# Row-maximum score pass reworked to compute two heads at once in the two halves of the PE rows, with wider head stacks, regrouped loads and a new unit schedule

A Trainium2 kernel in raw Bass, reviewed for correctness before it was run.

## The reference

~~~python
import numpy as np
import jax
import jax.numpy as jnp
def _softmax(x, axis=-1):
    return jax.nn.softmax(x, axis=axis)
def _gelu(x):
    return jax.nn.gelu(x, approximate=True)
def _silu(x):
    return jax.nn.silu(x)
def _sigmoid(x):
    return jax.nn.sigmoid(x)
def _layernorm(x, axis=-1, eps=1e-05):
    m = jnp.mean(x, axis=axis, keepdims=True)
    v = jnp.var(x, axis=axis, keepdims=True)
    return (x - m) / jnp.sqrt(v + eps)
def _scatter_add(tgt, idx, src, axis=0):
    return tgt.at[idx].add(src)
def _segment_sum(src, seg, n):
    return jax.ops.segment_sum(src, seg, n)
kernel_name = 'mk_seq_postln_d1_jaxref_r4_5de41b'
def setup_inputs(seed: int=0):
    np.random.seed(seed)
    _w = jnp.asarray
    def _L0_attn_setup():
        import jax, jax.numpy as jnp
        import numpy as np
        B, S, D, H = (2, 512, 256, 16)
        HD = D // H
        LN_EPS = 1e-05
        key = jax.random.key(seed)
        ks = jax.random.split(key, 8)
        inv = 1.0 / np.sqrt(D)
        return {'embedded': jax.random.normal(ks[0], (B, S, D), dtype=jnp.float32), 'Wq': jax.random.normal(ks[1], (D, D), dtype=jnp.float32) * inv, 'bq': jax.random.normal(ks[2], (D,), dtype=jnp.float32) * 0.01, 'Wk': jax.random.normal(ks[3], (D, D), dtype=jnp.float32) * inv, 'bk': jax.random.normal(ks[4], (D,), dtype=jnp.float32) * 0.01, 'Wv': jax.random.normal(ks[5], (D, D), dtype=jnp.float32) * inv, 'bv': jax.random.normal(ks[6], (D,), dtype=jnp.float32) * 0.01, 'gamma': jnp.ones((D,), dtype=jnp.float32), 'beta': jnp.zeros((D,), dtype=jnp.float32)}
    _L0_attn_in = _L0_attn_setup()
    def _L0_ffn_setup():
        import jax, jax.numpy as jnp
        import numpy as np
        D_IN, D_HID = (256, 1024)
        def _ternary(key, shape):
            return jax.random.randint(key, shape, -1, 2).astype(jnp.float32)
        def _tlin(x, w, s):
            return jnp.einsum('bsi,oi->bso', x, w) * s
        key = jax.random.key(seed)
        ks = jax.random.split(key, 12)
        inv = lambda fan: 1.0 / np.sqrt(fan).astype(np.float32)
        return {'x': jax.random.normal(ks[0], (4, 512, D_IN), dtype=jnp.float32), 'w1_w': _ternary(ks[1], (D_HID, D_IN)), 'w1_s': jax.random.uniform(ks[2], (D_HID,), dtype=jnp.float32) * inv(D_IN), 'w2_w': _ternary(ks[3], (D_HID, D_IN)), 'w2_s': jax.random.uniform(ks[4], (D_HID,), dtype=jnp.float32) * inv(D_IN), 'h1_w': _ternary(ks[5], (D_HID, D_HID)), 'h1_s': jax.random.uniform(ks[6], (D_HID,), dtype=jnp.float32) * inv(D_HID), 'h2_w': _ternary(ks[7], (D_HID, D_HID)), 'h2_s': jax.random.uniform(ks[8], (D_HID,), dtype=jnp.float32) * inv(D_HID), 'w3_w': _ternary(ks[9], (D_IN, D_HID)), 'w3_s': jax.random.uniform(ks[10], (D_IN,), dtype=jnp.float32) * inv(D_HID)}
    _L0_ffn_in = _L0_ffn_setup()
    _d = {'L0_attn_embedded': _L0_attn_in['embedded'], 'L0_attn_Wq': _L0_attn_in['Wq'], 'L0_attn_bq': _L0_attn_in['bq'], 'L0_attn_Wk': _L0_attn_in['Wk'], 'L0_attn_bk': _L0_attn_in['bk'], 'L0_attn_Wv': _L0_attn_in['Wv'], 'L0_attn_bv': _L0_attn_in['bv'], 'L0_attn_gamma': _L0_attn_in['gamma'], 'L0_attn_beta': _L0_attn_in['beta'], 'L0_ffn_w1_w': _L0_ffn_in['w1_w'], 'L0_ffn_w1_s': _L0_ffn_in['w1_s'], 'L0_ffn_w2_w': _L0_ffn_in['w2_w'], 'L0_ffn_w2_s': _L0_ffn_in['w2_s'], 'L0_ffn_h1_w': _L0_ffn_in['h1_w'], 'L0_ffn_h1_s': _L0_ffn_in['h1_s'], 'L0_ffn_h2_w': _L0_ffn_in['h2_w'], 'L0_ffn_h2_s': _L0_ffn_in['h2_s'], 'L0_ffn_w3_w': _L0_ffn_in['w3_w'], 'L0_ffn_w3_s': _L0_ffn_in['w3_s']}
    _x0 = _d['L0_attn_embedded']
    _d['L0_attn_embedded'] = jax.random.normal(jax.random.fold_in(jax.random.key(seed), 1), (8, 512, 256), dtype=_x0.dtype)
    del _x0
    return _d
def reference(L0_attn_embedded, L0_attn_Wq, L0_attn_bq, L0_attn_Wk, L0_attn_bk, L0_attn_Wv, L0_attn_bv, L0_attn_gamma, L0_attn_beta, L0_ffn_w1_w, L0_ffn_w1_s, L0_ffn_w2_w, L0_ffn_w2_s, L0_ffn_h1_w, L0_ffn_h1_s, L0_ffn_h2_w, L0_ffn_h2_s, L0_ffn_w3_w, L0_ffn_w3_s):
    def _L0_attn_ref(embedded, Wq, bq, Wk, bk, Wv, bv, gamma, beta):
        import jax, jax.numpy as jnp
        import numpy as np
        B, S, D, H = (2, 512, 256, 16)
        HD = D // H
        LN_EPS = 1e-05
        b, s, d = embedded.shape
        q = embedded @ Wq.T + bq
        k = embedded @ Wk.T + bk
        v = embedded @ Wv.T + bv
        q = q.reshape(b, s, H, HD).transpose(0, 2, 1, 3)
        k = k.reshape(b, s, H, HD).transpose(0, 2, 1, 3)
        v = v.reshape(b, s, H, HD).transpose(0, 2, 1, 3)
        qk = jnp.einsum('bhqd,bhkd->bhqk', q, k)
        qk = jnp.where(jnp.isnan(qk), -jnp.inf, qk)
        qk = qk / jnp.float32(np.sqrt(s))
        p = jax.nn.softmax(qk, axis=-1)
        p = jnp.where(jnp.isnan(p), 0.0, p)
        v = jnp.where(jnp.isnan(v), 0.0, v)
        mask = jnp.triu(jnp.ones((s, s), dtype=p.dtype), k=0)
        p = p * mask
        z = jnp.einsum('bhqk,bhkd->bhqd', p, v)
        z = z.reshape(b, s, d)
        x = embedded + z
        mu = jnp.mean(x, axis=-1, keepdims=True)
        var = jnp.mean(jnp.square(x - mu), axis=-1, keepdims=True)
        out = (x - mu) * jax.lax.rsqrt(var + LN_EPS) * gamma + beta
        return out
    def _L0_ffn_ref(x, w1_w, w1_s, w2_w, w2_s, h1_w, h1_s, h2_w, h2_s, w3_w, w3_s):
        import jax, jax.numpy as jnp
        import numpy as np
        D_IN, D_HID = (256, 1024)
        def _ternary(key, shape):
            return jax.random.randint(key, shape, -1, 2).astype(jnp.float32)
        def _tlin(x, w, s):
            return jnp.einsum('bsi,oi->bso', x, w) * s
        h = jax.nn.silu(_tlin(x, w1_w, w1_s)) * _tlin(x, w2_w, w2_s)
        h = jax.nn.gelu(_tlin(h, h1_w, h1_s), approximate=False)
        h = jax.nn.gelu(_tlin(h, h2_w, h2_s), approximate=False)
        return _tlin(h, w3_w, w3_s)
    x = L0_attn_embedded
    x = _layernorm(x + _L0_attn_ref(x, L0_attn_Wq, L0_attn_bq, L0_attn_Wk, L0_attn_bk, L0_attn_Wv, L0_attn_bv, L0_attn_gamma, L0_attn_beta), axis=-1)
    x = _layernorm(x + _L0_ffn_ref(x, L0_ffn_w1_w, L0_ffn_w1_s, L0_ffn_w2_w, L0_ffn_w2_s, L0_ffn_h1_w, L0_ffn_h1_s, L0_ffn_h2_w, L0_ffn_h2_s, L0_ffn_w3_w, L0_ffn_w3_s), axis=-1)
    return x
_drawn_inputs = setup_inputs
def setup_inputs(seed=0):
    import zlib
    import numpy as np
    out = dict(_drawn_inputs(seed))
    spreads = {'L0_attn_gamma': (1.0, 0.2), 'L0_attn_beta': (0.0, 0.1)}
    factors = {'L0_attn_Wq': 8.0,
     'L0_attn_bq': 8.0,
     'L0_attn_Wk': 8.0,
     'L0_attn_bk': 64.0,
     'L0_attn_Wv': 3.527,
     'L0_attn_bv': 25.341,
     'L0_ffn_w1_w': 8.0,
     'L0_ffn_w1_s': 8.0,
     'L0_ffn_w2_w': 8.0,
     'L0_ffn_w2_s': 8.0,
     'L0_ffn_h1_w': 8.0,
     'L0_ffn_h1_s': 8.0,
     'L0_ffn_h2_w': 8.0,
     'L0_ffn_h2_s': 8.0,
     'L0_ffn_w3_w': 8.0,
     'L0_ffn_w3_s': 8.0}
    for name, (base, spread) in spreads.items():
        noise = np.random.default_rng([zlib.crc32(name.encode()), seed]).standard_normal(out[name].shape)
        drawn = base * np.exp(spread * noise) if base else spread * noise
        out[name] = jnp.asarray(drawn.astype(out[name].dtype))
    for name, factor in factors.items():
        out[name] = (out[name] * factor).astype(out[name].dtype)
    return out
~~~

## The kernel before

This version passed the check below.

Parts that the change does not touch are left out, as marked.

~~~python
from contextlib import ExitStack
import concourse.bass as bass
from concourse import mybir
F32 = mybir.dt.float32
F32R = mybir.dt.float32r
I32 = mybir.dt.int32
ALU = mybir.AluOpType
ACT = mybir.ActivationFunctionType
AX = mybir.AxisListType
P = 128
B, S, D = 8, 512, 256
H, HD = 16, 16
DH = 1024
QT = S // P
DT = D // P
HT = DH // P
QUAD = 4
NQUAD = H // QUAD
SPLIT = 4 * HD
ROWS = SPLIT + 2
VW = HD + 1
VX = 288
EPS = 1e-5
PIECE = 1024
BEHIND = 2
STAGES = 6
SCALE = 1.0 / float(S) ** 0.5
RSQRT_SEED = float(0x5F3759DF)
TINY = 1e-30
NEWTON = 3
STEPS = NQUAD * QT
RING = 4
LAG = 2
X_AT = 5
MAXES = H * QT // 2
SAFE_SQUARES = 1e34
PAIRS = 2 * H
X2_CUT = 3 * P
KB = 1024
def build_program(nc, x, xT, wqT, wkT, wvT, bqk, bv, gamma, beta, w1T, w2T, h1T, h2T, scales,
                  w3T, s3, ident, out):
    base = (nc.sbuf_base + 63) // 64 * 64
    top = [base]
    def place(name, shape, dt, at=None):
        size = 4
        for n in shape[1:]:
            size *= n
        where = top[0] if at is None else at
        if at is None:
            top[0] += (size + 31) // 32 * 32
        return nc.alloc_sbuf_tensor_at(name, shape, dt, offset=where)
    def both(name, shape, at=None):
        rounded = place(name, shape, F32R, at)
        return rounded, rounded[:].bitcast(F32)
    W1 = place("w1", [P, DT, DH], F32R)
    W2 = place("w2", [P, DT, DH], F32R)
# ... lines 57 to 59 left out
    WQ = place("wq", [P, DT, D], F32)
    WK = place("wk", [P, DT, D], F32)
    WV = place("wv", [P, DT, D], F32)
    A = top[0]
    hidA_hi, hidA_hif = both("hidA_hi", [P, HT, S])
    hidA_full = place("hidA_full", [P, HT, S], F32, top[0])
    hidA_lo, hidA_lof = both("hidA_lo", [P, HT, S])
    Z = place("z", [P, QT, D], F32, A)
    XB = place("x_plus_beta", [P, QT, D], F32, A + 4 * KB)
    PM = place("diag_probs", [P, 2, QUAD, P], F32, A + 24 * KB)
    QKlo, QKlo_f = both("qk_lo", [P, 2 * DT, S], A + 8 * KB)
    QKf = place("qk_full", [P, 2 * DT, S], F32, A + 16 * KB)
    QKhi, QKhi_f = both("qk_hi", [P, 2 * DT, S], A + 24 * KB)
    C = top[0]
    hidC_hi, hidC_hif = both("hidC_hi", [P, HT, S])
    hidC_full = place("hidC_full", [P, HT, S], F32, top[0])
    hidC_lo, hidC_lof = both("hidC_lo", [P, HT, S])
    X2hi, X2hif = both("x2T_hi", [P, DT, S], C)
    X2lo, X2lof = both("x2T_lo", [P, DT, S], C + 4 * KB)
    SIL = place("gate", [P, 2, S], F32, C + 8 * KB)
    PT = place("probsT", [P, RING, QUAD, S], F32, C)
    SQ = place("qk_squares", [P, 2 * DT, S], F32, C + 24 * KB)
    RAW = [place(f"raw_weights{n}", [P, PIECE], F32, at) for n, at in enumerate(
        (C, C + 4 * KB, C + 8 * KB, C + 12 * KB, A, A + 4 * KB))]
    ABS = place("raw_weights_lost", [P, 2, PIECE], F32, C + 16 * KB)
    XT = place("xT_sb", [P, DT, S], F32)
    ZB = place("z_blocks", [P, HD, 2 * HD], F32)
    ST, ST_f = both("stacks", [ROWS, 2, QUAD, 2, S])
    VXT = place("v_ones", [P, QT, VX], F32)
    X = place("x_tok", [P, QT, D], F32)
    Vm = place("v_negative", [P, QT, D], F32, top[0])
    T1 = place("scaled_y", [P, QT, D], F32, top[0])
    OUT = place("out_tok", [P, QT, D], F32)
    GAM = place("gamma_b", [P, D], F32)
    BET = place("beta_b", [P, D], F32)
    BV = place("bv_b", [P, D], F32)
    S3 = place("s3_b", [P, D], F32)
    ID = place("ident_sb", [P, P], F32)
    MASK = place("mask", [P, P], F32)
    ONE = place("ones_col", [P, 32], F32)
    WB = place("w_chunk", [P, 2, S], F32)
    BQK = place("bqk", [P, 2 * DT], F32)
    SC = place("scales", [P, 4, HT], F32)
    NEGM = place("neg_max", [P, 2, P], F32)
    MROW, MROW_f = both("max_rows", [MAXES, 2, 2, P])
    QSUM = place("qk_square_sums", [P, 2 * DT], F32)
    QSUM1 = place("qk_square_sum", [P, 1], F32)
    TABLE = place("table_loads", [P, 2], F32)
    GRANT = place("guard_skipped", [P, STEPS + 1], F32)
    REC = place("rec", [P, HD], F32)
    STAT = place("stats", [P, QT, 6], F32)
    MV = place("mean_var", [P, QT, 2], F32)
    NV = place("neg_half_var", [P, QT], F32)
    NY = place("rstd", [P, QT], F32)
    NY_i = NY[:].bitcast(I32)
    NT = place("newton_tmp", [P, QT], F32)
    LOST = place("lost", [P, 32], F32)
    LOST1 = place("lost_row", [P, 1], F32)
    ONESF = place("ones_f", [P, 1], F32)
    FLAG = place("inexact", [1, 1], I32)
    BOUNDED = place("scores_bounded", [1, 1], I32)
    assert top[0] <= nc.sbuf_usable_end, top[0] - nc.sbuf_usable_end
    qk_rows = nc.dram_tensor("qk_rows", [4, D, 2, S], F32, kind="Internal").ap()
    max_rows = nc.dram_tensor("max_rows_d", [2, H * QT * P], F32, kind="Internal").ap()
    with ExitStack() as ctx:
        PS = ctx.enter_context(nc.psum_tensor("PS", [P, 8, 512], F32))
        def sem(name):
            return ctx.enter_context(nc.semaphore(name))
# ... lines 128 to 142 left out
        v_taken, v_step, v_ready = sem("v_taken"), sem("v_step"), sem("v_ready")
        scored = sem("scored")
        maxed = sem("maxed")
        max_turned = sem("max_turned")
        max_hi_done, max_split = sem("max_hi_done"), sem("max_split")
        scoredT = sem("scoredT")
        exp_done = sem("exp_done")
        probs_ready = sem("probs_ready")
# ... lines 151 to 164 left out
        def per_batch(engine, body):
            body(0, True, False)
            with engine.Fori(1, B - 1) as b:
                body(b, False, False)
            body(B - 1, False, True)
        def after(engine, s, b, n, count):
            value = n * b + count
            if isinstance(value, int) and value <= 0:
                return
            engine.wait_ge(s, value)
        LOADS_S, LOADS_T = 16, 32
        IN_PER_BATCH = 2 * LOADS_S + 2 * LOADS_T
        def after_stack(engine, b, group, transposed):
            had = (2 * LOADS_S + (group // 2) * LOADS_T + LOADS_T) if transposed else (group // 2 + 1) * LOADS_S
            after(engine, stack_in[group % 2], b, IN_PER_BATCH, had)
        def pairs_beside(layer, m, half):
            n = ((layer - 2) * HT + m) * 2 + half
            return [n + 1] * (n + 1 < PAIRS) if n else [0, 1]
        TURNS = {(3, 0, 0): 0, (3, HT - 1, 1): 1}
        def bank1(m, which):
            return 4 + (2 * m + 2 + which) % 4
        def bank23(m):
            return 4 + (m + 2) % 4
        def bank_qk(n):
            return (6, 7, 0, 1)[n]
        START_BANKS = (0, 2, 6)
        CHUNKS = 2 * HT + 2 * 2 * HT + QT * 4
        def x2_part(part):
            if part == 0:
                return PS[:, 4:4 + DT, 0:X2_CUT], slice(0, X2_CUT)
            return PS[:, 6, 0:DT * P].rearrange("p (c s) -> p c s", c=DT), slice(X2_CUT, S)
        PIECES = [(src, w, k, PIECE // w.shape[2])
                  for src, w in ((w1T, W1), (w2T, W2), (h1T, G1), (h2T, G2), (w3T, W3))
                  for k in range(0, w.shape[1], PIECE // w.shape[2])]
        N_CONSTS = 6
        @block.sync
        def _(sp):
            sp.dma_start(XT[:], xT[0:D, :].rearrange("(t p) s -> p t s", p=P)).then_inc(xT_in, 16)
            sp.dma_start(WK[:], wkT.rearrange("(t p) m -> p t m", p=P)).then_inc(qk_w_in, 16)
            sp.dma_start(WV[:], wvT.rearrange("(t p) m -> p t m", p=P)).then_inc(v_w_in, 16)
            sp.dma_start(SC[:], scales.rearrange("p (n t) -> p n t", n=4)).then_inc(consts_in, 16)
            sp.dma_start(BV[:], bv.rearrange("(a d) -> a d", a=1).to_broadcast([P, D])).then_inc(consts_in, 16)
            sp.dma_start(ID[:], ident).then_inc(consts_in, 16)
            for t, src in ((GAM, gamma), (BET, beta), (S3, s3)):
                sp.dma_start(t[:], src.rearrange("(a d) -> a d", a=1).to_broadcast([P, D])).then_inc(consts_in, 16)
            def load_stacks(b, group, transposed):
                n, back = 2 * H, 2 * QUAD * (group - 1)
                if group >= 2:
                    after(sp, scoredT if transposed else scored, b, n, back)
                else:
                    after(sp, scored if transposed else scoredT, b, n, back + n - (0 if transposed else n))
                if group == 0 and not transposed:
                    after(sp, rows_stored, b, 8 * 16, 8 * 16)
                rows = qk_rows.rearrange("r (d h) a s -> (r d) h a s", d=HD)
                sp.dma_start(ST_f[0:SPLIT, group % 2, :, :, :],
                             rows[:, group * QUAD:(group + 1) * QUAD, :, :]).then_inc(stack_in[group % 2], 16)
                if transposed:
                    if group % 2 == 0:
                        after(sp, max_stored, b, 32, 16 * (group // 2 + 1))
                    sp.dma_start(ST_f[SPLIT:ROWS, group % 2, :, 0, :],
                                 max_rows[:, group * QUAD * S:(group + 1) * QUAD * S].rearrange(
                                     "r (h s) -> r h s", h=QUAD)).then_inc(stack_in[group % 2], 16)
            def store_rows(b):
                for part, done, products in ((QKhi_f, qk_biased, ((0, 1), (0, 2))), (QKlo_f, qk_split, ((2, 3), (1, 3)))):
                    for a in range(2):
                        after(sp, done, b, 2 * DT, (a + 1) * DT)
# ... lines 231 to 243 left out
            def start_attention(b):
                store_max(b, 0)
                load_stacks(b, 0, True)
                store_max(b, 1)
            def feed_forward(b, last, general):
                def hidden(src, m):
                    return lambda c: (src.rearrange("(k p) m -> p k m", p=P)[:, 4 * c:4 * c + 4, m * P:(m + 1) * P], (4, P))
                def head_group(g):
                    if not last:
                        load_stacks(b + 1, g, False)
                if not general:
                    if not last:
                        for g in range(NQUAD):
                            load_stacks(b + 1, g, False)
                        start_attention(b + 1)
                    return
# ... lines 260 to 363 left out
        def _(act):
# ... lines 365 to 394 left out
            def body(b, first, last):
# ... lines 396 to 418 left out
                for layer, full in ((2, hidC_full), (3, hidA_full)):
                    for m in range(HT):
                        after(act, ffn23, b, 2 * HT, (layer - 2) * HT + m + 1)
                        nc.scalar.activation(full[:, m, :], PS[:, bank23(m), :], ACT.Gelu,
                                             scale=SC[:, layer, m:m + 1]).then_inc(gelu_done, 1)
                if not last:
                    nc.scalar.activation(TABLE[:, 1:2], ONESF[:], ACT.Exp)
# ... lines 426 to 435 left out
            act.wait_ge(consts_in, 16 * N_CONSTS)
            for n in range(len(PIECES) + BEHIND):
                if n < len(PIECES):
                    round_piece(n)
                if n >= BEHIND:
                    sum_lost(n - BEHIND)
                if 0 <= n - BEHIND < len(PIECES) - STAGES:
                    act.wait_ge(lost_summed, n - BEHIND + 1)
                    load_piece(n - BEHIND + STAGES)
            act.wait_ge(lost_summed, len(PIECES))
            per_batch(act, body)
        @block.vector
        def _(dve):
            nc.vector.memset(ONESF[:], 1.0).then_inc(consts_set, 1)
            nc.vector.memset(ST_f[SPLIT:ROWS, :, :, 1, :], 1.0).then_inc(consts_set, 1)
            nc.vector.memset(VXT[:], 1.0).then_inc(consts_set, 1)
            nc.vector.memset(NEGM[:], 0.0).then_inc(consts_set, 1)
            def take_v(b):
                after(dve, v_proj, b, QT, QT)
                after(dve, pv_done, b, STEPS, 0)
                nc.vector.tensor_tensor(
                    v_part(slice(0, QT)),
                    PS[:, 2:4, :].rearrange("p a (t h e) -> p (a t) h e", t=2, e=HD),
                    BV[:].rearrange("p (a h e) -> p a h e", a=1, e=HD).to_broadcast([P, QT, H, HD]),
                    ALU.add).then_inc(v_taken, 1)
            def v_part(t):
                return VXT[:, t, 0:H * VW].rearrange("p t (h e) -> p t h e", e=VW)[:, :, :, 0:HD]
            def guard_v(b, t):
                after(dve, v_taken, b, 1, 1)
                if t == 0:
                    after(dve, out_stored, b, 16, -16)
                v, negative = v_part(slice(t, t + 1)), Vm[:, t:t + 1, :].rearrange("p t (h e) -> p t h e", e=HD)
                nc.vector.tensor_scalar(negative, v, 0.0, None, ALU.min).then_inc(v_step, 1)
                after(dve, v_step, b, QT, t + 1)
                nc.vector.scalar_tensor_tensor(out=v, in0=v, scalar=0.0, in1=negative,
                                               op0=ALU.max, op1=ALU.add).then_inc(v_ready, 1)
            def row_max(b, pair, bank=None):
                h, half = divmod(pair, 2)
                bank = 2 * half if bank is None else bank
                after(dve, scored, b, PAIRS, pair + 1)
                at = h % (H // 2) * QT + 2 * half
                nc.vector.tensor_reduce(NEGM[:, h // (H // 2), at:at + 2],
                                        PS[:, bank:bank + 2, :], AX.X, ALU.max,
                                        negate=True).then_inc(maxed, 1)
            def sum_squares(b):
                after(dve, squared, b, 2 * DT, 2 * DT)
                nc.vector.tensor_reduce(QSUM1[:], QSUM[:], AX.X, ALU.add).then_inc(squares_summed, 1)
            def split_max(b, half):
                after(dve, max_turned, b, 2, half + 1)
                after(dve, max_stored, b, 32, 0)
                nc.vector.tensor_copy(MROW[:, half, 0, :], PS[0:MAXES, 0, 0:P]).then_inc(max_hi_done, 1)
                if half == 0:
                    nc.vector.tensor_scalar(BOUNDED[:], PS[0:1, 0, P:P + 1], SAFE_SQUARES, None,
                                            ALU.is_le).then_inc(range_known, 1)
                after(dve, max_hi_done, b, 2, half + 1)
                nc.vector.tensor_tensor(MROW[:, half, 1, :], PS[0:MAXES, 0, 0:P], MROW_f[:, half, 0, :],
                                        ALU.subtract).then_inc(max_split, 1)
            def guard(b, s, bounded):
                if bounded:
                    after(dve, exp_done, b, 2 * STEPS, 2 * s + 2)
                    nc.vector.memset(GRANT[:, s:s + 1], 0.0).then_inc(probs_ready, 2)
                    return
                for pair in range(2):
                    after(dve, exp_done, b, 2 * STEPS, 2 * s + pair + 1)
                    p = PT[:, s % RING, 2 * pair:2 * pair + 2, :]
                    nc.vector.tensor_scalar(p, p, 0.0, None, ALU.max).then_inc(probs_ready, 1)
            def take_z(b, g):
                after(dve, pv_done, b, STEPS, QT * (g + 1))
                nc.vector.transpose(ZB[:], PS[:, 4 + g % 2, :].rearrange("p (r c) -> p c r", c=HD)).then_inc(zT_taken, 1)
                after(dve, zT_taken, b, NQUAD, g + 1)
                nc.vector.tensor_scalar(REC[:].rearrange("p (c e) -> p c e", e=1), ZB[:, :, HD:HD + 1], TINY, None,
                                        ALU.max).then_inc(rec_done, 1)
                after(dve, rec_done, b, 2 * NQUAD, 2 * g + 1)
                nc.vector.reciprocal(REC[:], REC[:]).then_inc(rec_done, 1)
                after(dve, rec_done, b, 2 * NQUAD, 2 * g + 2)
                nc.vector.tensor_tensor(
                    Z[:, g, :].rearrange("p (c e) -> p c e", e=HD), ZB[:, :, 0:HD],
                    REC[:].rearrange("p (c e) -> p c e", e=1).to_broadcast([P, HD, HD]), ALU.mult).then_inc(z_taken, 1)
            def rstd(tiles, step, b, n, count, meanwhile=None):
                done = [count]
                y, nv, t = NY[:, tiles], NV[:, tiles], NT[:, tiles]
                one = tiles.stop - tiles.start == 1
                def then(ins, wait=True):
                    done[0] += 1
                    ins.then_inc(step, 1)
                    if wait:
                        after(dve, step, b, n, done[0])
# ... lines 523 to 542 left out
            N_NORM = 2 + RS1
            N_TILE = 2 * N_NORM + 3
            N12 = QT * N_TILE
            def norm_steps(b, count):
                n = [count]
                def then(ins, wait=True):
                    n[0] += 1
                    ins.then_inc(norm_step, 1)
                    if wait:
                        after(dve, norm_step, b, N12, n[0])
                return n, then
            def statistics(src, t, b, n, then, meanwhile=None):
                then(nc.vector.bn_stats(STAT[:, t, :], src[:, t, :]))
                nc.vector.memset(NT[:, t:t + 1], 0.0)
# ... lines 557 to 582 left out
            N_LAST = 3 * QT + RS
            def add_y(b, tiles, back=0):
                for t in tiles:
                    if t == 0:
# ... lines 587 to 627 left out
            def body(b, first, last):
# ... lines 629 to 631 left out
                with dve.If(bounded):
                    attention(b, first, True)
                with dve.Else():
                    attention(b, first, False)
                split_x2(b)
                if not last:
                    take_v(b + 1)
                for m in range(HT):
                    after(dve, gate_done, b, HT, m + 1)
                    after(dve, ffn1, b, 2 * HT, 2 * m + 2)
                    if m == 0 and not last:
                        after(dve, qk_split, b, 2 * DT, 4 * DT)
                    if m == 4 and not last:
                        sum_squares(b + 1)
                        after(dve, rows_stored, b, 8 * 16, 16 * 16)
                    nc.vector.scalar_tensor_tensor(out=hidA_full[:, m, :], in0=PS[:, bank1(m, 1), :],
                                                   scalar=SC[:, 1, m:m + 1], in1=SIL[:, m % 2, :],
                                                   op0=ALU.mult, op1=ALU.mult).then_inc(up_done, 1)
                    after(dve, up_done, b, HT, m + 1)
                    nc.vector.tensor_copy(hidA_hi[:, m, :], hidA_full[:, m, :]).then_inc(hi_done, 1)
                for layer, full, hi in ((2, hidC_full, hidC_hi), (3, hidA_full, hidA_hi)):
                    for m in range(HT):
                        if not last:
                            for half in range(2):
                                if (layer, m, half) in TURNS:
                                    split_max(b + 1, TURNS[layer, m, half])
                                for pair in pairs_beside(layer, m, half):
                                    row_max(b + 1, pair)
                        after(dve, gelu_done, b, 2 * HT, (layer - 2) * HT + m + 1)
                        nc.vector.tensor_copy(hi[:, m, :], full[:, m, :]).then_inc(hi_done, 1)
                        if not last and layer == 2 and m < QT:
                            guard_v(b + 1, m)
                add_y(b, range(QT - 1))
                if last:
                    last_norm(B)
            dve.wait_ge(consts_in, 16 * N_CONSTS)
            dve.wait_ge(consts_set, 4)
            take_v(0)
            for t in range(QT):
                guard_v(0, t)
            sum_squares(0)
            for half in range(2):
                for pair in range(half * H, half * H + H):
                    row_max(0, pair, START_BANKS[pair % 3])
                split_max(0, half)
            dve.wait_ge(lost_summed, len(PIECES))
            nc.vector.tensor_reduce(LOST1[:], LOST[:, 0:len(PIECES)], AX.X, ALU.add).then_inc(lost_row_summed, 1)
            dve.wait_ge(lost_all_summed, 1)
            nc.vector.tensor_scalar(FLAG[:], PS[0:1, 7, 0:1], 0.0, None, ALU.not_equal).then_inc(flag_set, 1)
            per_batch(dve, body)
        @block.tensor
        def _(pe):
            def project(b, parts):
                after(pe, xT_in, b, 16, 16)
                for n in parts:
# ... lines 687 to 691 left out
                    for k in range(DT):
                        ins = nc.tensor.matmul(PS[:, bank_qk(n), :], w[:, k, c * P:(c + 1) * P], XT[:, k, :],
                                               start=(k == 0), stop=(k == DT - 1))
                    ins.then_inc(qk_proj, 1)
            def project_v(b, tiles):
                if isinstance(b, int) and b == 0:
                    pe.wait_ge(v_w_in, 16)
                for t in tiles:
                    for k in range(DT):
                        ins = nc.tensor.matmul(PS[:, 2 + t // 2, t % 2 * D:(t % 2 + 1) * D],
                                               XT[:, k, t * P:(t + 1) * P], WV[:, k, :],
                                               start=(k == 0), stop=(k == DT - 1))
                    ins.then_inc(v_proj, 1)
            def row_scores(b, pair, behind_turn=False, banks=(0, 2)):
                h, half = divmod(pair, 2)
                if h % QUAD == 0 and half == 0:
                    after_stack(pe, b, h // QUAD, False)
                if pair == 0:
                    after(pe, qk_biased, b, 2 * DT, 2 * DT)
                elif pair == 1:
                    after(pe, v_taken, b, 1, 1)
                elif pair >= len(banks):
                    after(pe, maxed, b, PAIRS, pair - len(banks) + 1)
                if behind_turn:
                    after(pe, max_split, b, 2, 1)
                for n, qt in enumerate((2 * half, 2 * half + 1)):
                    ins = nc.tensor.matmul(PS[:, banks[pair % len(banks)] + n, :],
                                           ST[0:SPLIT, (h // QUAD) % 2, h % QUAD, 0, qt * P:(qt + 1) * P],
                                           ST[0:SPLIT, (h // QUAD) % 2, h % QUAD, 1, :],
                                           start=True, stop=True)
                ins.then_inc(scored, 1)
            def keep_warm(bank, products):
                for _ in range(products):
                    nc.tensor.matmul(PS[:, bank, :], W1[:, 0, 0:P], W1[:, 0, 0:512], start=True, stop=True)
            def turn_max(b, half, pairs):
                after(pe, maxed, b, PAIRS, pairs)
                if half == 0:
                    after(pe, squares_summed, b, 1, 1)
                    nc.tensor.matmul(PS[0:1, 0, P:P + 1], QSUM1[:], ONESF[:], start=True, stop=True)
                nc.tensor.transpose(PS[:, 0, 0:P], NEGM[:, half, :], ID[:]).then_inc(max_turned, 1)
            def scores_T(b, s):
                g, kt = divmod(s, QT)
                if kt == 0:
                    after_stack(pe, b, g, True)
                for pair in range(2):
                    if s:
                        after(pe, exp_done, b, 2 * STEPS, 2 * s + pair - 1)
                    else:
                        after(pe, max_split, b, 2, 2)
                        after(pe, maxed, b, PAIRS, PAIRS)
                    for j in (2 * pair, 2 * pair + 1):
                        ins = nc.tensor.matmul(PS[:, j, :], ST[:, g % 2, j, 1, kt * P:(kt + 1) * P],
                                               ST[:, g % 2, j, 0, :], start=True, stop=True)
                    ins.then_inc(scoredT, 1)
            def values(b, s):
                g, kt = divmod(s, QT)
                bank = 4 + g % 2
                if kt == 0:
                    if g < 2:
                        after(pe, y_taken, b, QT, g - 1)
                    else:
                        after(pe, zT_taken, b, NQUAD, g - 1)
                after(pe, probs_ready, b, 2 * STEPS, 2 * s + 2)
                after(pe, v_ready, b, QT, QT)
                lo, hi = kt * P, (kt + 1) * P
                for j in range(QUAD):
                    nc.tensor.matmul(PS[32 * j:32 * j + 32, bank, lo:S], ONE[:, 0:32],
                                     PT[:, s % RING, j, lo:S], start=(kt == 0), stop=False,
                                     skip_group_check=True)
                if kt:
                    for j in range(QUAD):
                        h = g * QUAD + j
                        nc.tensor.matmul(PS[32 * j:32 * j + 32, bank, 0:lo], VXT[:, kt, VW * h:VW * h + 32],
                                         PT[:, s % RING, j, 0:lo], start=False, stop=False,
                                         skip_group_check=True)
                after(pe, diag_ready, b, STEPS, s + 1)
                for j in range(QUAD):
                    h = g * QUAD + j
                    ins = nc.tensor.matmul(PS[32 * j:32 * j + HD, bank, lo:hi], VXT[:, kt, VW * h:VW * h + HD],
                                           PM[:, s % 2, j, :], start=False, stop=(kt == QT - 1),
                                           skip_group_check=True)
                ins.then_inc(pv_done, 1)
            def turn_x2(b, part, last):
                if part == 0:
                    after(pe, zT_taken, b, NQUAD, NQUAD)
                elif not last:
                    after(pe, qk_biased, b, 2 * DT, 2 * DT + 1)
                bank, tokens = x2_part(part)
                for t in range(tokens.start // P, tokens.stop // P):
                    after(pe, x2_ready, b, QT, t + 1)
                    for c in range(DT):
                        at = t * P - tokens.start
                        ins = nc.tensor.transpose(bank[:, c, at:at + P], X[:, t, c * P:(c + 1) * P], ID[:])
                ins.then_inc(x2_turned, 1)
            def feed_forward(b, last, general):
                chunk = [0]
                def beside(layer, m, half):
                    if last:
                        return
                    pairs = pairs_beside(layer, m, half)
                    if (layer, m, half) in TURNS:
                        turn_max(b + 1, TURNS[layer, m, half], pairs[0] if pairs else PAIRS)
                    for pair in pairs:
                        row_scores(b + 1, pair, behind_turn=(layer, m, half) == (3, 0, 1))
                def product(out, kts, weights, data, when, signal, per_chunk, swapped=False, halfway=None):
                    for k in range(kts):
                        if halfway is not None and k == kts // 2:
                            halfway()
                        if when is not None:
                            after(pe, lo_done, b, 3 * HT, when + k + 1)
                        if general and k % per_chunk == 0:
                            c = chunk[0]
                            chunk[0] += 1
                            after(pe, chunk_in[c % 2], b, CHUNKS // 2 * 16, 16 * (c // 2 + 1))
                        for part in (0, 1):
                            d = data(k)[2 * general + part]
                            if general:
                                width = D if swapped else P
                                w = WB[:, c % 2, (k % per_chunk) * width:(k % per_chunk + 1) * width]
                            else:
                                w = weights(k)
                            ins = nc.tensor.matmul(out, d if swapped else w, w if swapped else d,
                                                   start=(k == 0 and part == 0), stop=(k == kts - 1 and part == 1))
                        if general and k % per_chunk == per_chunk - 1 and k < kts - 1:
                            ins.then_inc(chunk_used, 1)
                    ins.then_inc(signal, 1)
                    if general:
                        nc.tensor.drain().then_inc(chunk_used, 1)
                for m in range(HT):
                    for which, w in ((0, W1), (1, W2)):
                        if m == 0:
                            after(pe, x2_split, b, 2, 2)
                            if not last:
                                after(pe, qk_biased, b, 2 * DT, 2 * DT + 2)
                        if m >= 2:
                            after(pe, (gate_done, up_done)[which], b, HT, m - 1)
                        product(PS[:, bank1(m, which), :], DT, lambda k: w[:, k, m * P:(m + 1) * P],
                                lambda k: (X2hi[:, k, :], X2lo[:, k, :], X2hif[:, k, :], X2lof[:, k, :]),
                                None, ffn1, DT)
                for layer, w, (hi, lo, hif, lof) in (
                        (2, G1, (hidA_hi, hidA_lo, hidA_hif, hidA_lof)),
                        (3, G2, (hidC_hi, hidC_lo, hidC_hif, hidC_lof))):
                    for m in range(HT):
                        beside(layer, m, 0)
                        if layer == 2 and m < 4:
                            after(pe, (gate_done, up_done)[m % 2], b, HT, 7 + m // 2)
                        else:
                            after(pe, gelu_done, b, 2 * HT, (layer - 2) * HT + m - 3)
                        product(PS[:, bank23(m), :], HT, lambda k: w[:, k, m * P:(m + 1) * P],
                                lambda k: (hi[:, k, :], lo[:, k, :], hif[:, k, :], lof[:, k, :]),
                                (layer - 2) * HT if m == 0 else None, ffn23, 4,
                                halfway=lambda: beside(layer, m, 1))
                for t in range(QT):
                    if not last and t * LAG % QT == 0:
                        scores_T(b + 1, t * LAG // QT)
                    tok = slice(t * P, (t + 1) * P)
                    after(pe, gelu_done, b, 2 * HT, HT + 5 + t)
                    product(PS[:, bank23(t), 0:D], HT, lambda k: W3[:, k, :],
                            lambda k: (hidA_hi[:, k, tok], hidA_lo[:, k, tok], hidA_hif[:, k, tok], hidA_lof[:, k, tok]),
                            2 * HT if t == 0 else None, y_done, 2, swapped=True)
            pe.wait_ge(qk_w_in, 16 * 2)
            project(0, range(2 * DT))
            project_v(0, range(QT))
            pe.wait_ge(consts_set, 4)
            pe.wait_ge(consts_in, 16 * N_CONSTS)
            for half in range(2):
                for pair in range(half * H, half * H + H):
                    row_scores(0, pair, behind_turn=pair == H + 2, banks=START_BANKS)
                if half == 1:
                    pe.wait_ge(w_rounded, 1)
                    keep_warm(4, 5)
                turn_max(0, half, (half + 1) * H)
            keep_warm(4, 3)
            for s in range(LAG):
                scores_T(0, s)
                keep_warm(4, 2)
            pe.wait_ge(lost_row_summed, 1)
            nc.tensor.matmul(PS[0:1, 7, 0:1], LOST1[:], ONESF[:], start=True, stop=True).then_inc(lost_all_summed, 1)
            pe.wait_ge(masks_set, 4)
            inexact = []
            def body(b, first, last):
# ... lines 873 to 877 left out
                if first:
                    pe.wait_ge(flag_set, 1)
                    inexact.append(pe.value_load(FLAG[0:1, 0:1], min_val=0, max_val=1))
                    pe.wait_ge(w_rounded, len(PIECES))
                if not last:
                    project(b + 1, range(DT))
                else:
                    keep_warm(7, 8)
                turn_x2(b, 0, last)
                if not last:
                    project(b + 1, range(DT, 2 * DT))
                    project_v(b + 1, range(QT - 1))
                else:
                    keep_warm(7, 32)
                turn_x2(b, 1, last)
                if not last:
                    project_v(b + 1, range(QT - 1, QT))
                else:
                    keep_warm(7, 4)
                with pe.If(inexact[0]):
                    feed_forward(b, last, True)
                with pe.Else():
                    feed_forward(b, last, False)
            per_batch(pe, body)
_INS = {
# ... lines 903 to 906 left out
def kernel(L0_attn_embedded, L0_attn_Wq, L0_attn_bq, L0_attn_Wk, L0_attn_bk, L0_attn_Wv, L0_attn_bv,
# ... lines 908 to 934 left out
    args = {name: nc.dram_tensor(name + "_dram", shape, F32, kind="ExternalInput").ap()
            for name, shape in _INS.items()}
    args["out"] = nc.dram_tensor("out_dram", (B * S, D), F32, kind="ExternalOutput").ap()
# ... lines 938 to 941 left out
~~~

## The change

The pass that finds each query row's score maximum used only 64 of the PE array's 128 rows. The change widens `ST` to 128 partitions, packs two heads in partitions 0–63 and two in 64–127, and issues the two halves as row-tiled matmuls into separate PSUM banks. Work is now counted in 16 units of two heads by two query tiles, with one unit beside each hidden block of the feed-forward. The second turn of the maxima moves to just after the last hidden block.

~~~diff
--- before.py
+++ after.py
@@ -34,8 +34,9 @@
 X_AT = 5
 MAXES = H * QT // 2
 SAFE_SQUARES = 1e34
 PAIRS = 2 * H
+UNITS = H
 X2_CUT = 3 * P
 KB = 1024
 def build_program(nc, x, xT, wqT, wkT, wvT, bqk, bv, gamma, beta, w1T, w2T, h1T, h2T, scales,
                   w3T, s3, ident, out):
@@ -83,9 +84,9 @@
         (C, C + 4 * KB, C + 8 * KB, C + 12 * KB, A, A + 4 * KB))]
     ABS = place("raw_weights_lost", [P, 2, PIECE], F32, C + 16 * KB)
     XT = place("xT_sb", [P, DT, S], F32)
     ZB = place("z_blocks", [P, HD, 2 * HD], F32)
-    ST, ST_f = both("stacks", [ROWS, 2, QUAD, 2, S])
+    ST, ST_f = both("stacks", [P, 2, QUAD, 2, S])
     VXT = place("v_ones", [P, QT, VX], F32)
     X = place("x_tok", [P, QT, D], F32)
     Vm = place("v_negative", [P, QT, D], F32, top[0])
     T1 = place("scaled_y", [P, QT, D], F32, top[0])
@@ -171,24 +172,24 @@
             value = n * b + count
             if isinstance(value, int) and value <= 0:
                 return
             engine.wait_ge(s, value)
-        LOADS_S, LOADS_T = 16, 32
+        LOADS_S, LOADS_T = 32, 32
         IN_PER_BATCH = 2 * LOADS_S + 2 * LOADS_T
         def after_stack(engine, b, group, transposed):
             had = (2 * LOADS_S + (group // 2) * LOADS_T + LOADS_T) if transposed else (group // 2 + 1) * LOADS_S
             after(engine, stack_in[group % 2], b, IN_PER_BATCH, had)
-        def pairs_beside(layer, m, half):
-            n = ((layer - 2) * HT + m) * 2 + half
-            return [n + 1] * (n + 1 < PAIRS) if n else [0, 1]
-        TURNS = {(3, 0, 0): 0, (3, HT - 1, 1): 1}
+        def unit_beside(layer, m, half):
+            n = (layer - 2) * HT + m
+            return [n] if half == 1 else []
+        TURNS = {(3, 0, 0): 0}
         def bank1(m, which):
             return 4 + (2 * m + 2 + which) % 4
         def bank23(m):
             return 4 + (m + 2) % 4
         def bank_qk(n):
             return (6, 7, 0, 1)[n]
-        START_BANKS = (0, 2, 6)
+        START_BANKS = (0, 4)
         CHUNKS = 2 * HT + 2 * 2 * HT + QT * 4
         def x2_part(part):
             if part == 0:
                 return PS[:, 4:4 + DT, 0:X2_CUT], slice(0, X2_CUT)
@@ -209,17 +210,28 @@
                 sp.dma_start(t[:], src.rearrange("(a d) -> a d", a=1).to_broadcast([P, D])).then_inc(consts_in, 16)
             def load_stacks(b, group, transposed):
                 n, back = 2 * H, 2 * QUAD * (group - 1)
                 if group >= 2:
-                    after(sp, scoredT if transposed else scored, b, n, back)
+                    if transposed:
+                        after(sp, scoredT, b, n, back)
+                    else:
+                        after(sp, scored, b, UNITS, back // 2)
+                elif transposed:
+                    after(sp, scored, b, UNITS, back // 2 + UNITS)
                 else:
-                    after(sp, scored if transposed else scoredT, b, n, back + n - (0 if transposed else n))
+                    after(sp, scoredT, b, n, back)
                 if group == 0 and not transposed:
                     after(sp, rows_stored, b, 8 * 16, 8 * 16)
                 rows = qk_rows.rearrange("r (d h) a s -> (r d) h a s", d=HD)
-                sp.dma_start(ST_f[0:SPLIT, group % 2, :, :, :],
-                             rows[:, group * QUAD:(group + 1) * QUAD, :, :]).then_inc(stack_in[group % 2], 16)
-                if transposed:
+                if not transposed:
+                    for side in range(2):
+                        heads = group * QUAD + 2 * side
+                        sp.dma_start(ST_f[side * SPLIT:(side + 1) * SPLIT, group % 2, :, 0, :],
+                                     rows[:, heads:heads + 2, :, :].rearrange("p h a s -> p (h a) s")).then_inc(
+                                         stack_in[group % 2], 16)
+                else:
+                    sp.dma_start(ST_f[0:SPLIT, group % 2, :, :, :],
+                                 rows[:, group * QUAD:(group + 1) * QUAD, :, :]).then_inc(stack_in[group % 2], 16)
                     if group % 2 == 0:
                         after(sp, max_stored, b, 32, 16 * (group // 2 + 1))
                     sp.dma_start(ST_f[SPLIT:ROWS, group % 2, :, 0, :],
                                  max_rows[:, group * QUAD * S:(group + 1) * QUAD * S].rearrange(
@@ -468,16 +480,17 @@
                 nc.vector.tensor_scalar(negative, v, 0.0, None, ALU.min).then_inc(v_step, 1)
                 after(dve, v_step, b, QT, t + 1)
                 nc.vector.scalar_tensor_tensor(out=v, in0=v, scalar=0.0, in1=negative,
                                                op0=ALU.max, op1=ALU.add).then_inc(v_ready, 1)
-            def row_max(b, pair, bank=None):
-                h, half = divmod(pair, 2)
-                bank = 2 * half if bank is None else bank
-                after(dve, scored, b, PAIRS, pair + 1)
-                at = h % (H // 2) * QT + 2 * half
-                nc.vector.tensor_reduce(NEGM[:, h // (H // 2), at:at + 2],
-                                        PS[:, bank:bank + 2, :], AX.X, ALU.max,
-                                        negate=True).then_inc(maxed, 1)
+            def row_max(b, unit, bank=0):
+                i, half = divmod(unit, 2)
+                after(dve, scored, b, UNITS, unit + 1)
+                for side in range(2):
+                    h = i // 2 * QUAD + i % 2 + 2 * side
+                    at = h % (H // 2) * QT + 2 * half
+                    nc.vector.tensor_reduce(NEGM[:, h // (H // 2), at:at + 2],
+                                            PS[:, bank + 2 * side:bank + 2 * side + 2, :], AX.X, ALU.max,
+                                            negate=True).then_inc(maxed, 1)
             def sum_squares(b):
                 after(dve, squared, b, 2 * DT, 2 * DT)
                 nc.vector.tensor_reduce(QSUM1[:], QSUM[:], AX.X, ALU.add).then_inc(squares_summed, 1)
             def split_max(b, half):
@@ -654,10 +667,12 @@
                         if not last:
                             for half in range(2):
                                 if (layer, m, half) in TURNS:
                                     split_max(b + 1, TURNS[layer, m, half])
-                                for pair in pairs_beside(layer, m, half):
-                                    row_max(b + 1, pair)
+                                for unit in unit_beside(layer, m, half):
+                                    row_max(b + 1, unit)
+                            if layer == 3 and m == HT - 1:
+                                split_max(b + 1, 1)
                         after(dve, gelu_done, b, 2 * HT, (layer - 2) * HT + m + 1)
                         nc.vector.tensor_copy(hi[:, m, :], full[:, m, :]).then_inc(hi_done, 1)
                         if not last and layer == 2 and m < QT:
                             guard_v(b + 1, m)
@@ -670,10 +685,10 @@
             for t in range(QT):
                 guard_v(0, t)
             sum_squares(0)
             for half in range(2):
-                for pair in range(half * H, half * H + H):
-                    row_max(0, pair, START_BANKS[pair % 3])
+                for unit in range(half * UNITS // 2, (half + 1) * UNITS // 2):
+                    row_max(0, unit, START_BANKS[unit % 2])
                 split_max(0, half)
             dve.wait_ge(lost_summed, len(PIECES))
             nc.vector.tensor_reduce(LOST1[:], LOST[:, 0:len(PIECES)], AX.X, ALU.add).then_inc(lost_row_summed, 1)
             dve.wait_ge(lost_all_summed, 1)
@@ -701,25 +716,27 @@
                         ins = nc.tensor.matmul(PS[:, 2 + t // 2, t % 2 * D:(t % 2 + 1) * D],
                                                XT[:, k, t * P:(t + 1) * P], WV[:, k, :],
                                                start=(k == 0), stop=(k == DT - 1))
                     ins.then_inc(v_proj, 1)
-            def row_scores(b, pair, behind_turn=False, banks=(0, 2)):
-                h, half = divmod(pair, 2)
-                if h % QUAD == 0 and half == 0:
-                    after_stack(pe, b, h // QUAD, False)
-                if pair == 0:
+            def row_scores(b, unit, behind_turn=False, banks=(0,)):
+                i, half = divmod(unit, 2)
+                group, slot = i // 2, i % 2 * 2
+                if unit % (UNITS // NQUAD) == 0:
+                    after_stack(pe, b, group, False)
+                if unit == 0:
                     after(pe, qk_biased, b, 2 * DT, 2 * DT)
-                elif pair == 1:
                     after(pe, v_taken, b, 1, 1)
-                elif pair >= len(banks):
-                    after(pe, maxed, b, PAIRS, pair - len(banks) + 1)
+                elif unit >= len(banks):
+                    after(pe, maxed, b, PAIRS, 2 * (unit - len(banks) + 1))
                 if behind_turn:
                     after(pe, max_split, b, 2, 1)
                 for n, qt in enumerate((2 * half, 2 * half + 1)):
-                    ins = nc.tensor.matmul(PS[:, banks[pair % len(banks)] + n, :],
-                                           ST[0:SPLIT, (h // QUAD) % 2, h % QUAD, 0, qt * P:(qt + 1) * P],
-                                           ST[0:SPLIT, (h // QUAD) % 2, h % QUAD, 1, :],
-                                           start=True, stop=True)
+                    for side in range(2):
+                        rows = slice(side * SPLIT, (side + 1) * SPLIT)
+                        ins = nc.tensor.matmul(PS[:, banks[unit % len(banks)] + 2 * side + n, :],
+                                               ST[rows, group % 2, slot, 0, qt * P:(qt + 1) * P],
+                                               ST[rows, group % 2, slot + 1, 0, :],
+                                               start=True, stop=True)
                 ins.then_inc(scored, 1)
             def keep_warm(bank, products):
                 for _ in range(products):
                     nc.tensor.matmul(PS[:, bank, :], W1[:, 0, 0:P], W1[:, 0, 0:512], start=True, stop=True)
@@ -787,13 +804,12 @@
                 chunk = [0]
                 def beside(layer, m, half):
                     if last:
                         return
-                    pairs = pairs_beside(layer, m, half)
                     if (layer, m, half) in TURNS:
-                        turn_max(b + 1, TURNS[layer, m, half], pairs[0] if pairs else PAIRS)
-                    for pair in pairs:
-                        row_scores(b + 1, pair, behind_turn=(layer, m, half) == (3, 0, 1))
+                        turn_max(b + 1, TURNS[layer, m, half], H)
+                    for unit in unit_beside(layer, m, half):
+                        row_scores(b + 1, unit, behind_turn=(layer, m) == (3, 0))
                 def product(out, kts, weights, data, when, signal, per_chunk, swapped=False, halfway=None):
                     for k in range(kts):
                         if halfway is not None and k == kts // 2:
                             halfway()
@@ -840,8 +856,10 @@
                         product(PS[:, bank23(m), :], HT, lambda k: w[:, k, m * P:(m + 1) * P],
                                 lambda k: (hi[:, k, :], lo[:, k, :], hif[:, k, :], lof[:, k, :]),
                                 (layer - 2) * HT if m == 0 else None, ffn23, 4,
                                 halfway=lambda: beside(layer, m, 1))
+                if not last:
+                    turn_max(b + 1, 1, PAIRS)
                 for t in range(QT):
                     if not last and t * LAG % QT == 0:
                         scores_T(b + 1, t * LAG // QT)
                     tok = slice(t * P, (t + 1) * P)
@@ -854,13 +872,14 @@
             project_v(0, range(QT))
             pe.wait_ge(consts_set, 4)
             pe.wait_ge(consts_in, 16 * N_CONSTS)
             for half in range(2):
-                for pair in range(half * H, half * H + H):
-                    row_scores(0, pair, behind_turn=pair == H + 2, banks=START_BANKS)
+                for unit in range(half * UNITS // 2, (half + 1) * UNITS // 2):
+                    row_scores(0, unit, behind_turn=unit == UNITS // 2, banks=START_BANKS)
                 if half == 1:
                     pe.wait_ge(w_rounded, 1)
-                    keep_warm(4, 5)
+                    after(pe, maxed, 0, PAIRS, PAIRS - 2)
+                    keep_warm(START_BANKS[UNITS % 2], 5)
                 turn_max(0, half, (half + 1) * H)
             keep_warm(4, 3)
             for s in range(LAG):
                 scores_T(0, s)
~~~

## The check

The check is the build for the chip, then a run in the instruction-level simulator with its race detector on. The run must end, and the outputs must be finite and agree with the reference within bounds. The ways it can end:

A. it passes
B. a data race: two accesses to the same memory (SBUF, PSUM or DRAM) that nothing orders, a PSUM bank conflict among them
C. a semaphore race: a wait that different increments can meet, or an increment or clear that is not ordered with a wait and can change what the wait sees
D. deadlock or hang: instructions wait on each other for ever, whether the build finds the cycle, the simulator stops, or the run times out
E. NaN or inf turns up in an output or on the way
F. wrong values: finite, but they differ from the reference by more than the check allows
G. a read of memory that was never written or still holds another tile's data, or an access out of bounds
H. the build refuses the kernel: no space, an operand or instruction that the hardware rules do not allow, or a check of the builder such as low-precision accumulation
I. the chip stops the program with an error

## The review, before the run

**Stacks, shape (least trust).** `ST` grows from `[ROWS, ...]` with `ROWS` = 66 to `[P, ...]`. `row_scores` slices partitions explicitly with `rows = slice(side * SPLIT, (side + 1) * SPLIT)`. `scores_T` lies outside every hunk and still reads `ST[:, g % 2, j, 1, kt * P:(kt + 1) * P]` against `ST[:, g % 2, j, 0, :]`. That `:` used to mean 66 rows (64 product rows plus two max/ones rows). It now means a contraction over 128 rows.

Writers of rows 66–127:
- With last index 0, the row-pass DMA writes `ST_f[side * SPLIT:(side + 1) * SPLIT, group % 2, :, 0, :]`. In the transposed pass those rows hold leftover q and k of the row pass.
- With last index 1, there is no writer in the code shown. The row-pass loads touch only index 0. The transposed load covers `ST_f[0:SPLIT, ...]`. The ones come from `memset(ST_f[SPLIT:ROWS, :, :, 1, :], 1.0)`, which is rows 64 and 65 only.
- `ST` has its own space, not an overlay, so no other tensor fills those bytes. The untouched code was written for a 66-row tensor.

The stationary operand of every `scores_T` matmul therefore contains 62 never-written rows, which the simulator holds as NaN. As the Trainium skill's "TensorE: Matmul & The Clock Gate" states, the product is `lhsT.T @ rhs`, so every partition row enters the sum. All scores become NaN at `scores_T(0, 0)`, before the batch loop. These inputs stay far below `SAFE_SQUARES`, so the bounded branch of `guard` does not clamp the probabilities. NaN passes through exp, `values`, `take_z` and the norms to the output. Without the NaN fill, the stale index-0 rows would multiply garbage.

**`stack_in` counts.** A row load is two DMAs, 32, matching `LOADS_S`. Each parity then sees 32, 64, 96, 128, and `IN_PER_BATCH` is 128. Safe.

**Stack reuse.** Group 2 waits for 4 units and group 3 for 8, exactly the units of the slot's previous group. Transposed groups 0 and 1 wait for 12 and 16 units. The next batch's row loads wait on `scoredT`. Row loads use last index 0, so the persistent ones in rows 64–65 at index 1 survive. The startup memset and the first upper-half loads touch disjoint bytes.

**Head layout.** `"p h a s -> p (h a) s"` puts q in `slot` and k in `slot + 1`. `h = i // 2 * QUAD + i % 2 + 2 * side` matches both the load and the bank. Safe.

**Row tiles and PSUM.** The two sides start at partitions 0 and 64 and write banks `b + n` and `b + 2 + n`. Concurrent row tiles therefore never share a bank, which the Trainium skill's "PSUM — Partial Sum Buffer" requires. Feed-forward products stay in banks 4–7.

**`scored` and `maxed`.** There are 16 and 32 increments per batch. Single buffering waits for `2 * unit`; at startup, banks 0 and 4 wait for `2 * (unit - 1)`. Turn 0 needs 16, which is units 0–7 and heads 0–7. Safe.

**Startup `keep_warm`.** It writes bank 0 after `maxed` reaches 30, so unit 14 has been read. Unit 15 is in banks 4–7. Safe.

**Deadlock.** DVE reaches `split_max(b + 1, 1)` before waiting for the last gelu. PE's second `turn_max` needs only `maxed` = 32, which DVE has already given. Unit 8 waits for `max_split` 1, and DVE reaches that before `row_max(8)`. SP's non-general order follows the same counts. The general path is not entered, because ternary weights times 8 round exactly.

**Which failure shows.** The cause is a read of unwritten SBUF. The simulator supplies NaN for it, so the visible failure is most likely a non-finite value. A report naming the unwritten read is the main alternative.

A 0.03, B 0.04, C 0.02, D 0.05, E 0.48, F 0.03, G 0.32, H 0.02, I 0.01

Forecast: E

## The result

The version read memory that it had not written, or went out of bounds.

~~~text
RuntimeError: Attempt to read data for sbuf tensor stacks_83 (id: 40) accessed memory that's partially uninitialized
~~~

## The repair

A later version passed the same check. Against the failing version:

~~~diff
--- before.py
+++ after.py
@@ -751,20 +751,20 @@
                 if kt == 0:
                     after_stack(pe, b, g, True)
                 for pair in range(2):
                     if s:
                         after(pe, exp_done, b, 2 * STEPS, 2 * s + pair - 1)
                     else:
                         after(pe, max_split, b, 2, 2)
                         after(pe, maxed, b, PAIRS, PAIRS)
                     for j in (2 * pair, 2 * pair + 1):
-                        ins = nc.tensor.matmul(PS[:, j, :], ST[:, g % 2, j, 1, kt * P:(kt + 1) * P],
-                                               ST[:, g % 2, j, 0, :], start=True, stop=True)
+                        ins = nc.tensor.matmul(PS[:, j, :], ST[0:ROWS, g % 2, j, 1, kt * P:(kt + 1) * P],
+                                               ST[0:ROWS, g % 2, j, 0, :], start=True, stop=True)
                     ins.then_inc(scoredT, 1)
             def values(b, s):
                 g, kt = divmod(s, QT)
                 bank = 4 + g % 2
                 if kt == 0:
                     if g < 2:
                         after(pe, y_taken, b, QT, g - 1)
                     else:
                         after(pe, zT_taken, b, NQUAD, g - 1)
~~~

## Why

**The fault.** The change widened the head stacks from `both("stacks", [ROWS, 2, QUAD, 2, S])` to `both("stacks", [P, 2, QUAD, 2, S])`, that is from 66 partitions to 128. The matmul in `scores_T` was left as it stood:

`ins = nc.tensor.matmul(PS[:, j, :], ST[:, g % 2, j, 1, kt * P:(kt + 1) * P],` with moving operand `ST[:, g % 2, j, 0, :]`.

Its leading `:` takes its extent from the declaration. Before the change it meant 64 product rows plus the two rows of maxima and ones. After the change it means all 128 partitions.

**Who writes what the stationary operand reads.** That operand has last index 1. Its writers in the printed code are:
- the transposed load `ST_f[0:SPLIT, group % 2, :, :, :]`, partitions 0–63;
- the start-up memset `ST_f[SPLIT:ROWS, :, :, 1, :]`, partitions 64–65.

The new row-pass load goes to `ST_f[side * SPLIT:(side + 1) * SPLIT, group % 2, :, 0, :]`. It reaches partitions 64–127 but only at last index 0. So 62 partitions, 66–127, are never written at last index 1. The moving operand at last index 0 is fully written, but its partitions 66–127 hold q and k left by the row pass.

**Order of events.** `row_scores` reads last index 0 in exactly the two 64-partition halves that the loads filled, so that pass does not meet unwritten bytes. `scores_T(0, 0)` comes next among the stack readers, in the start-up loop `for s in range(LAG):`. It waits for `stack_in[0]` to reach 2 × 32 + 32 = 96, which is met. Its first matmul then reads 128 partitions of which 66 are written. That fits "accessed memory that's partially uninitialized" for `stacks_83`.

**The repair.** It replaces `:` by `0:ROWS` in both operands of that one matmul. Both are needed, because the two operands must cover the same contraction rows. The contraction is again 64 product rows plus two, as in the version before the change. This is a cure: it removes the unwritten rows from the sum and the stale q and k rows with them. Filling rows 66–127 with ones would have quieted the checker and added stale products to every score. Filling them with zeros would have given the right sum, since the stale rows are finite (both not run).

The repair changes nothing else, and the repaired version passed. The new load layout, the 16 units, the counts, the second `turn_max` and the moved `keep_warm` are therefore not part of this fault.

**Not settled.** The message names neither the instruction nor the operand; that it was the stationary operand at `scores_T(0, 0)` comes from counting writers and from the repair. No run shows what values would have come out had the read been allowed.

## On a chip

It could do harm on a chip: by the product `lhsT.T @ rhs` in the Trainium skill's "TensorE: Matmul & The Clock Gate", partitions 66–127 would add whatever bytes lie in the stationary rows times leftover q and k to every score, and nothing in the code would stop it. If those bytes happened to be zero the scores would come out right; with other bytes they would in general be wrong. This rests on that page and on the code; no chip run is shown.

## The review in hindsight

The review found the cause. It put the widened `ST` first, noticed that `scores_T` lies outside every hunk, listed the writers by partition and last index, and counted the 62 unwritten rows. The repair confirms that place and no other.

It chose the wrong letter at the last step: "The simulator supplies NaN for it, so the visible failure is most likely a non-finite value." That assumed the read goes through and the damage shows later as a value. The review had just written "The cause is a read of unwritten SBUF", which is case G in its own words. The read precedes any product made from it, so the question of how it fails first pointed to the read. The run shows the simulator rejecting a read of the stacks.

The chain after that, with all scores NaN and the NaN carried through exp, `values` and `take_z` to the output, was never reached and is not supported by any run. The points closed as safe, such as the `stack_in`, `scored` and `maxed` counts and the bank use, are consistent with the repaired version passing.

## What to carry to other kernels

When a tensor's partition extent is enlarged, search every use that slices it with a bare `:` in dim 0, including those in lines that were not edited. A matmul sums over every partition it is given, so a wider slice changes the contraction itself. For each such read, list the writers per partition and per remaining index, since a new load may fill one index of the added rows and leave another untouched. An operand that still lacks a writer is a read of unwritten memory, and in the run above the simulator stopped on such a read.
